# A change to a kernel

A Trainium2 kernel in raw Bass. Each change is traced through the code before it is run; then its result is given, and at the end why.

## The inputs

From the reference program:

~~~python
kernel_name = 'mk_adaln_d1_jaxref_r8_a5ae19'
~~~

The reference program's inputs, by name, type and shape:

~~~text
L0_attn_x: float32 [2, 1024, 128]
L0_attn_in_proj_f: float32 [512, 128]
L0_attn_conv_w_f: float32 [256, 4]
L0_attn_conv_b_f: float32 [256]
L0_attn_x_proj_f: float32 [96, 256]
L0_attn_dt_w_f: float32 [256, 64]
L0_attn_dt_b_f: float32 [256]
L0_attn_A_log_f: float32 [256, 16]
L0_attn_D_f: float32 [256]
L0_attn_out_proj_f: float32 [128, 256]
L0_attn_in_proj_b: float32 [512, 128]
L0_attn_conv_w_b: float32 [256, 4]
L0_attn_conv_b_b: float32 [256]
L0_attn_x_proj_b: float32 [96, 256]
L0_attn_dt_w_b: float32 [256, 64]
L0_attn_dt_b_b: float32 [256]
L0_attn_A_log_b: float32 [256, 16]
L0_attn_D_b: float32 [256]
L0_attn_out_proj_b: float32 [128, 256]
L0_attn_ln_w: float32 [128]
L0_attn_ln_b: float32 [128]
L0_ffn_Wg: float32 [8, 128]
L0_ffn_W1: float32 [8, 128, 512]
L0_ffn_b1: float32 [8, 512]
L0_ffn_W2: float32 [8, 512, 128]
L0_ffn_b2: float32 [8, 128]
L0_c: float32 [2, 128]
L0_wmod: float32 [128, 768]
~~~

## The kernel

This version passes the check below. Parts that the changes do not touch are left out, as marked.

~~~python
import numpy as np
import concourse.bass as bass
from concourse import mybir
from contextlib import ExitStack
NB, L, D = 2, 1024, 128
DI, DS, DC, DR = 256, 16, 4, 64
E, TOPK, F = 8, 64, 512
P = 128
NH = DI // P
NBLK = L // P
CH = 512
NCH = L // CH
BPC = CH // P
# ... lines 14 to 16 left out
NT = NG * NH
PAD = DC - 1
FC = F // P
NPAIR = E // 2
EPS = 1e-5
# ... lines 22 to 34 stand in the diff
NORM_AT = {8: 0, 9: 1, 11: 2, 12: 3, 13: 4, 14: 5, 15: 6, 30: 7}
POW_AT = (9, 15)
NORM_ITEM_AT = {("LT", 0): 0, ("LT", 1): 1, ("LG", 0): 3, ("ST", 0): 7, ("ST", 1): 8, ("PT", 0): 31}
SOFTMAX_AT, CHOOSE_AT, SLOTS_AT = 6, 10, 28
CHOOSE_STEPS = [t for t in range(CHOOSE_AT, SLOTS_AT) if t % 9 != 0]
assert len(CHOOSE_STEPS) == 2 * (TOPK // 8)
def parts_of(kind):
    return 4 if kind == "X" else 2
def schedule():
# ... lines 44 to 54 left out
        for it in items:
# ... lines 56 to 62 left out
    for k, j in LAST_ITEMS:
        t = min(t for t in range(3, NH * DS) if not parts[at + t])
        parts[at + t] += [((k, j, NU - 2), 0), ((k, j, NU - 2), 1)]
    ends = [[it for it, p in row if p == parts_of(it[0]) - 1] for row in parts]
# ... lines 67 to 72 stand in the diff
ORDER += [(k, j, NU - 1) for k, j in LAST_ITEMS] + [(k, j, 1) for k, j in NORM_ITEMS]
NUMBER = {it: n for n, it in enumerate(ORDER)}
NFIRST = len(FIRST_ITEMS)
BY_ACT = ("B", "DT", "DU", "YT", "LT")
BY_DVE = ("X", "Z", "BT", "O", "LG", "ST", "PT")
def count_of(it, kinds):
    return sum(o[0] in kinds for o in ORDER[:NUMBER[it] + 1])
# ... lines 80 to 84 left out
def build_block(nc, x_d, mod_d, wpack_d, bcast_d, dtw_d, w1_d, w2_d, crow_d, out_d):
# ... lines 86 to 90 left out
    with ctx:
        def sb(name, shape):
            return ctx.enter_context(nc.sbuf_tensor(name, shape, fp32))
        def pb(name, shape):
            return ctx.enter_context(nc.psum_tensor(name, shape, fp32))
        def sem(name):
            return ctx.enter_context(nc.semaphore(name))
        x = sb("x", [P, NB, NBLK, D])
        acc = sb("acc", [P, NB, NBLK, D])
        hT = sb("hT", [P, NB, L + 2 * PAD])
        wp = sb("wp", [P, WCOLS])
        bias3 = ctx.enter_context(nc.sbuf_tensor("bias3", [3, 2, NH, P], mybir.dt.bfloat16))
        ones3 = ctx.enter_context(nc.sbuf_tensor("ones3", [3, 1], mybir.dt.bfloat16))
        part16 = ctx.enter_context(nc.sbuf_tensor("part16", [P, 2, NBIAS], mybir.dt.bfloat16))
        part32 = sb("part32", [P, NBIAS, 3])
# ... lines 106 to 108 left out
        xc = [area1[:, p, 0] for p in range(2)]
        delta = [area1[:, p, 1] for p in range(2)]
# ... lines 111 to 116 left out
        th = sb("th", [P, CH])
# ... lines 118 to 120 left out
        area3 = sb("area3", [P, 6 + NH, L])
        hs = area3[:, 0:3, :]
        Cb = area3[:, 3:6, :]
        yg = area3[:, 6:6 + NH, :]
        du = yg
        wtap = sb("wtap", [P, 2, DC, DI])
        Aneg = sb("Aneg", [P, 2, NH, DS])
# ... lines 128 to 130 left out
        scT = sb("scT", [P, 4, NB])
        modT = sb("modT", [P, 6, NB])
        g0 = sb("g0", [P, NB, D])
        g1 = sb("g1", [P, NB, D])
        b2g = sb("b2g", [P, NB, E])
# ... lines 136 to 139 left out
        yT = pb("yT", [P, NH, NBLK, P])
        dBu = [pb(f"dBu{i}", [P, CH]) for i in range(3)]
        pro = pb("pro", [P, CH])
        def bank(it):
            n = NUMBER[it]
            if n >= NLAST:
                return [pro, dBu[1]][(n - NLAST) % 2]
            if n < NFIRST:
                return [pro, yT[:, 0, 0:BPC], yT[:, 0, BPC:NBLK], yT[:, 1, 0:BPC], yT[:, 1, BPC:NBLK]][n % 5]
# ... lines 149 to 158 stand in the diff
        xvar_ready = sem("xvar_ready")
        xrstd_ready = sem("xrstd_ready")
        tanhc_ready = sem("tanhc_ready")
        aexp_ready = sem("aexp_ready")
        siluc_ready = sem("siluc_ready")
        mod_ready = sem("mod_ready")
        gab_ready = sem("gab_ready")
        modt_ready = sem("modt_ready")
        xn_ready = sem("xn_ready")
        xn_turned = sem("xn_turned")
# ... lines 169 to 174 stand in the diff
        pro_ready = sem("pro_ready")
        item_act = sem("item_act")
        item_dve = sem("item_dve")
        tanh_ready = sem("tanh_ready")
        delta_ready = sem("delta_ready")
        du_ready = sem("du_ready")
        c_stored = sem("c_stored")
        cb_ready = [sem(f"cb_ready{i}") for i in range(3)]
        da_ready = sem("da_ready")
# ... lines 184 to 219 left out
        def w(name, n=None):
            return wp[:, WAT[name]:WAT[name] + (dict(WPARTS)[name] if n is None else n)]
# ... lines 222 to 230 left out
        def wait_item(eng, *it):
            if it[0] in BY_ACT:
                eng.wait_ge(item_act, count_of(it, BY_ACT))
            else:
                eng.wait_ge(item_dve, count_of(it, BY_DVE))
        def chunks(u):
            return range(NCH) if u % 2 == 0 else range(NCH - 1, -1, -1)
        def wait_delta(eng, half, u):
            if u == 0:
# ... lines 240 to 252 stand in the diff
        cT, wmod = modp[:, 0:NB], modp[:, NB:NB + 6 * D]
        biasc = w("bias", NBIAS)
        b1c = w("b1").rearrange("p (e c) -> p e c", e=E)
        onehot = area1[:, :, :, :, :].rearrange("p a b c d -> p (a b c d)").rearrange(
# ... lines 257 to 259 left out
        w1s = dBuT[:, :, :, :].rearrange("p a b c -> p (a b c)").rearrange("p (e f) -> p e f", e=E)
# ... lines 261 to 284 left out
        gtmp = th[:, 3 * P:3 * P + NB * NPAIR * E].rearrange("p (b q e) -> p b q e", b=NB, q=NPAIR)
        top8 = sb("top8", [E, TOPK // 8, 8])
        block = ctx.enter_context(nc.Block())
        @block.sync
        def _(sp):
            def load_x(b):
                sp.dma_start(x[:, b], x_d[b].rearrange("(n p) d -> p n d", p=P)).then_inc(s_x, 16)
# ... lines 292 to 298 stand in the diff
            sp.wait_ge(s_x, 16)
            load_x(1)
            for g in range(NG):
                u, s = divmod(g, DS)
                if s == 0:
                    wait_item(sp, "B", 1, u)
                    sp.dma_start(crow_d[u], xdbl[DR + DS:XD, :]).then_inc(c_stored, 16)
                    sp.wait_ge(c_stored, 16 * (u + 1))
                if g >= 3:
                    sp.wait_ge(hc_done, NH * (g - 2))
                if g == NG - DS // 2:
                    wait_item(sp, "X", 3, NU - 1)
                    sp.wait_ge(var_ready, 2)
                    wait_item(sp, "LG", 0, 0)
                    for dst, lo, hi in ((w2a, 0, 4), (w2b, 4, 6), (w2c, 6, 8)):
                        sp.dma_start(dst, w2_d[lo:hi].rearrange("e (c p) h -> p e c h", p=P)).then_inc(s_w2, 16)
                sp.dma_start(Cb[:, g % 3, :], crow_d[u, s:s + 1, :].partition_broadcast(P)).then_inc(cb_ready[g % 3], 16)
            sp.wait_ge(dbu_ready, NCH * NT)
            sp.dma_start(w1s, w1_d.rearrange("e h f -> h e f")).then_inc(s_w1, 16)
            for b in range(NB):
                for c in range(NCH):
                    ns = slice(c * BPC, (c + 1) * BPC)
                    sp.wait_ge(x2_ready, NCH * b + c + 1)
                    sp.dma_start(out_d[b].rearrange("(n p) d -> p n d", p=P)[:, ns, :], x[:, b, ns, :]).then_inc(s_out, 16)
            sp.wait_ge(s_out, 16 * NB * NCH)
        @block.gpsimd
        def _(g_):
# ... lines 326 to 329 left out
            g_.memset(hT[:, :, :], 0.0).then_inc(s_c, 1)
# ... lines 331 to 337 left out
            g_.affine_select(out=emask[0:64, :, :], in_=emask[0:64, :, :], compare_op=ALU.not_equal, fill=1.0,
                             base=0, pattern=[[-2, NPAIR], [1, E]], channel_multiplier=0).then_inc(s_c, 1)
            g_.wait_ge(s_c, 9)
            g_.affine_select(out=emask[64:P, :, :], in_=emask[64:P, :, :], compare_op=ALU.not_equal, fill=1.0,
                             base=-1, pattern=[[-2, NPAIR], [1, E]], channel_multiplier=0).then_inc(s_c, 1)
# ... lines 343 to 347 left out
            def pool_du(half, u):
                _, _, par = unit(u)
                wait_delta(g_, half, u)
                for c in range(NCH):
                    wait_item(g_, "X", half * NCH + c, u)
                g_.tensor_tensor(du[:, half, :], delta[par][:, half, :], xc[par][:, half, :],
                                 ALU.mult).then_inc(du_ready, 1)
            pows = [0]
            def rstd_pow(b):
                pows[0] += 1
# ... lines 358 to 365 stand in the diff
                    pool_du(product_at(e), e // (DS * NH) + 1)
                g_.wait_ge(scan_done, NCH * (e + 1))
                g_.wait_ge(cb_ready[g % 3], 16 * (g // 3 + 1))
                if e >= 3:
                    g_.wait_ge(yacc_done, e - 2)
                g_.tensor_tensor(hc[:, e % 3, :], hs[:, e % 3, :], Cb[:, g % 3, :], ALU.mult).then_inc(hc_done, 1)
# ... lines 372 to 379 left out
        def _(act):
            cnt = [0]
            def then_wait(ins):
                cnt[0] += 1
                ins.then_inc(act_step, 1)
# ... lines 385 to 391 stand in the diff
            act.wait_ge(s_c, 10)
            def modulate(b):
                act.wait_ge(xn_turned, b + 1)
                for c in range(NCH):
                    src = yT[:, 0, c * BPC:(c + 1) * BPC].rearrange("p n t -> p (n t)") if b == 0 else dBu[1 + c][:, :]
                    last = nc.scalar.activation(hT[:, b, PAD + c * CH:PAD + (c + 1) * CH], src, ACT.Identity,
                                                bias=modT[:, 0, b:b + 1], scale=modT[:, 1, b:b + 1])
                last.then_inc(ht_ready, 1)
            modulate(0)
            def item_a(kind, j, u):
                b, dr, par = unit(u)
                it = (kind, j, u)
                src = flat(bank(it))
                half, c = divmod(j, NCH)
# ... lines 406 to 414 stand in the diff
                    nc.scalar.activation(xdbl[:, j * CH:(j + 1) * CH], src[0:XD, :], ACT.Copy).then_inc(item_act, 1)
                elif kind == "DT":
                    dst, func = (delta[par], ACT.Softplus) if u == 0 else (pre, ACT.Identity)
                    nc.scalar.activation(dst[:, half, c * CH:(c + 1) * CH], src, func,
                                         bias=dtb(dr, half)).then_inc(item_act, 1)
                elif kind == "DU":
                    nc.scalar.activation(duT[par][:, c * BPC:(c + 1) * BPC, half * P:(half + 1) * P],
                                         src.rearrange("p (n d) -> p n d", n=BPC), ACT.Copy).then_inc(item_act, 1)
                elif kind == "LT":
                    nc.scalar.activation(lnT[:, u, j * CH:(j + 1) * CH], src, ACT.Identity, bias=modT[:, 3, u:u + 1],
                                         scale=modT[:, 4, u:u + 1]).then_inc(item_act, 1)
                elif kind == "YT":
                    nc.scalar.activation(yg[:, half, c * CH:(c + 1) * CH], src, ACT.Copy).then_inc(item_act, 1)
            def softplus(u):
                _, _, par = unit(u)
                wait_item(act, "DT", NH * NCH - 1, u)
                for half in range(NH):
                    nc.scalar.activation(delta[par][:, half, :], pre[:, half, :], ACT.Softplus).then_inc(delta_ready, 1)
            def exp_tile(e):
                u, s, half = e // (DS * NH), e // NH % DS, e % NH
                _, dr, par = unit(u)
                if s == 0:
                    wait_delta(act, half, u)
                if e >= 3:
                    act.wait_ge(scan_done, NCH * (e - 2))
                nc.scalar.activation(dA[:, e % 3, :], delta[par][:, half, :], ACT.Exp,
                                     scale=Aneg[:, dr, half, s:s + 1]).then_inc(da_ready, 1)
            def scale_block(g, n):
                u, s = divmod(g, DS)
                _, _, par = unit(u)
                return nc.scalar.activation(dBuT[:, g % 2, n, :], duT[par][:, n, :], ACT.Copy,
                                            scale=bT[:, par, n, s:s + 1])
            def scale_blocks(g, ns):
                u = g // DS
                if g % DS == 0:
                    wait_item(act, "DU", 3, u)
                    wait_item(act, "BT", 0, u)
                if g >= 2:
                    act.wait_ge(dbu_ready, NCH * NH * (g - 1))
                for n in ns:
                    last = scale_block(g, n)
                if n == NBLK - 1:
                    last.then_inc(dbut_ready, 1)
            def logits_exp(b):
# ... lines 459 to 471 stand in the diff
            scale_blocks(1, low)
            for e in range(NT):
                g, half = divmod(e, NH)
                if e + 1 < NT:
                    exp_tile(e + 1)
# ... lines 477 to 493 left out
            def gathered_tokens(b):
                act.wait_ge(gathered, b + 1)
                nc.scalar.activation(exT[:, b, :], dBu[0][:, :], ACT.Identity,
                                     bias=modT[:, 3, b:b + 1], scale=modT[:, 4, b:b + 1]).then_inc(ext_ready, 1)
# ... lines 498 to 505 left out
            def keep_down(b, q):
                act.wait_ge(down_ready, b * NPAIR + q + 1)
                for e in (2 * q, 2 * q + 1):
                    last = nc.scalar.activation(eoT[:, e, :], down_bank(q)[:, e % 2 * TOPK:(e % 2 + 1) * TOPK], ACT.Identity,
                                                bias=b2g[:, b, e:e + 1], scale=modT[:, 5, b:b + 1])
# ... lines 511 to 523 left out
            def keep_eo(b, q):
                act.wait_ge(gcol_ready, 1)
                act.wait_ge(eo_turned, b * NPAIR + q + 1)
                nc.scalar.activation(eo[:, b, q, :], down_bank(q)[:, P:2 * P], ACT.Copy,
                                     scale=gcol[:, b, q:q + 1]).then_inc(eo_ready, 1)
# ... lines 529 to 550 left out
        def _(dve):
            cnt = [0]
            def step(ins):
                cnt[0] += 1
                ins.then_inc(dve_step, 1)
                dve.wait_ge(dve_step, cnt[0])
            def x_stats(b):
                rows = range(b * NBLK, (b + 1) * NBLK)
                rs = slice(b * NBLK, (b + 1) * NBLK)
                dve.wait_ge(s_x, 16 * (b + 1))
                for n in rows:
                    last = nc.vector.bn_stats(st[:, n, :], x[:, b, n % NBLK, :])
                step(last)
                for n in rows:
                    last = nc.vector.bn_aggr(mv[:, n, :], st[:, n, :])
                step(last)
                nc.vector.tensor_scalar(rstd[:, rs], mv[:, rs, 1], EPS, None, ALU.add).then_inc(xvar_ready, 1)
            def x_norm(b):
                dve.wait_ge(xrstd_ready, b + 1)
                for n in range(NBLK):
                    r = b * NBLK + n
                    last = nc.vector.tensor_scalar(acc[:, b, n, :], x[:, b, n, :], mv[:, r, 0:1], rstd[:, r:r + 1],
                                                   ALU.subtract, ALU.mult)
                last.then_inc(xn_ready, 1)
            x_stats(0)
            dve.wait_ge(s_m, 16)
            dve.wait_ge(tanhc_ready, 1)
            step(nc.vector.tensor_scalar(scT[:, 1, :], cT, 0.5, None, ALU.mult))
            step(nc.vector.scalar_tensor_tensor(scT[:, 2, :], scT[:, 0, :], 1.0, scT[:, 1, :], ALU.add, ALU.mult))
            for b in range(NB):
# ... lines 581 to 607 stand in the diff
                nc.vector.tensor_scalar(Aneg[:, :, :, :], Aneg[:, :, :, :], -1.0, None, ALU.mult)
                dve.wait_ge(s_c, 10)
                for dr in range(2):
# ... lines 611 to 625 stand in the diff
                    ga = gtemp[:, 0, b * D:(b + 1) * D]
                    nc.vector.tensor_tensor(g1[:, b, :], ga, lnw, ALU.mult)
# ... lines 628 to 638 stand in the diff
                src = flat(bank(it))
# ... lines 640 to 651 stand in the diff
                                          src[:, 0:NBLK * 2 * DS].rearrange("p (n s) -> p n s", n=NBLK)[:, :, 0:DS]
                                          ).then_inc(item_dve, 1)
                elif kind == "LG":
                    rs = slice(u * NBLK, (u + 1) * NBLK)
                    logits = src[:, 0:NBLK * E].rearrange("p (r e) -> p r e", e=E)
                    dve.wait_ge(pro_ready, NUMBER[it] + 1)
                    step(nc.vector.tensor_reduce(lmax[:, rs], logits, AX.X, ALU.max))
                    nc.vector.tensor_tensor(lg[:, rs, :], logits, lmax[:, rs].unsqueeze(2).to_broadcast([P, NBLK, E]),
                                            ALU.subtract).then_inc(item_dve, 1)
                elif kind == "ST":
                    dve.wait_ge(pro_ready, NUMBER[it] + 1)
                    nc.vector.tensor_copy(smT[:, j * CH:(j + 1) * CH], src[0:E, :]).then_inc(item_dve, 1)
                elif kind == "PT":
                    dve.wait_ge(pro_ready, NUMBER[it] + 1)
                    nc.vector.tensor_copy(posT[:, u].rearrange("p n e -> p (n e)"), src[:, 0:NBLK * E]).then_inc(item_dve, 1)
                elif kind == "O":
                    dst = acc[:, b, j * BPC:(j + 1) * BPC, :].rearrange("p n d -> p (n d)")
                    dve.wait_ge(pro_ready, NUMBER[it] + 1)
                    if dr == 0:
                        nc.vector.tensor_copy(dst, src).then_inc(item_dve, 1)
                    else:
                        nc.vector.tensor_tensor(dst, src, dst, ALU.add).then_inc(item_dve, 1)
            def norm_stage(b, stage):
                rows = range(b * NBLK, (b + 1) * NBLK)
                rs = slice(b * NBLK, (b + 1) * NBLK)
                src = acc if stage < 5 else x
# ... lines 678 to 683 left out
                elif stage in (1, 6):
# ... lines 685 to 687 left out
                    nc.vector.tensor_scalar(rstd[:, rs], mv[:, rs, 1], EPS, None, ALU.add).then_inc(var_ready, 1)
# ... lines 689 to 705 left out
            def scan_chunk(e, i):
# ... lines 707 to 716 left out
                if u % 2 == 0:
                    init = hs[:, e % 3, lo - 1:lo] if i else 0.0
                    nc.vector.tensor_tensor_scan(hs[:, e % 3, lo:hi], dA[:, e % 3, lo:hi], dBu[q % 3][:, :],
                                                 init, ALU.mult, ALU.add).then_inc(scan_done, 1)
                else:
                    init = hs[:, e % 3, hi:hi + 1] if i else 0.0
                    nc.vector.tensor_tensor_scan(hs[:, e % 3, lo:hi][:, ::-1], dA[:, e % 3, lo:hi][:, ::-1],
                                                 dBu[q % 3][:, ::-1], init, ALU.mult, ALU.add).then_inc(scan_done, 1)
            def gate(u, half):
                _, _, par = unit(u)
# ... lines 727 to 729 left out
                nc.vector.tensor_tensor(at, yT[:, half], at, ALU.mult).then_inc(gate_done, 1)
            def softmax(b):
# ... lines 732 to 735 left out
                nc.vector.tensor_tensor(sm[:, b], lg[:, rs, :], lsum[:, rs].unsqueeze(2).to_broadcast([P, NBLK, E]),
                                        ALU.mult).then_inc(sm_ready, 1)
            def choose(b, k):
                r, marking = divmod(k, 2)
                src = smT if r == 0 else smW[b]
# ... lines 741 to 746 left out
            def slots(b, stage):
# ... lines 748 to 752 left out
                else:
                    nc.vector.tensor_tensor(smW[b], smW[b], smT, ALU.mult).then_inc(pos_ready, 1)
# ... lines 755 to 761 left out
            def slots_shift(b):
# ... lines 763 to 765 left out
                nc.vector.tensor_tensor(slg[:, b], slogits, smax[:, b].unsqueeze(2).to_broadcast([P, NPAIR, E]),
                                        ALU.subtract).then_inc(slots_shifted, 1)
            def slots_weights(b):
# ... lines 769 to 772 left out
                step(nc.vector.tensor_reduce(gcol[:, b], gtmp[:, b], AX.X, ALU.add))
                ins = nc.vector.tensor_tensor(gcol[:, b], gcol[:, b], smax[:, b], ALU.mult)
                if b == 0:
                    ins.then_inc(gcol_ready, 1)
                else:
                    step(ins)
            def add_experts(b):
                for c in range(NCH):
# ... lines 781 to 798 stand in the diff
                scan_chunk(e, 0)
                if u > 0 and e % (NH * DS) in (1, 2):
                    gate(u - 1, e % (NH * DS) - 1)
# ... lines 802 to 807 stand in the diff
                    t = e % (NH * DS)
                    if t == SOFTMAX_AT:
                        softmax(0)
                    elif t in CHOOSE_STEPS:
                        choose(0, CHOOSE_STEPS.index(t))
                    elif SLOTS_AT <= t < SLOTS_AT + 3:
# ... lines 814 to 846 left out
            def keep_eo(b, q):
                dve.wait_ge(eo_turned, b * NPAIR + q + 1)
                nc.vector.tensor_scalar(eo[:, b, q, :], down_bank(q)[:, P:2 * P], gcol[:, b, q:q + 1], None,
                                        ALU.mult).then_inc(eo_ready, 1)
            for q in range(NPAIR):
                dve.wait_ge(turned, 2 * NPAIR + 2 * q + 2)
                nc.vector.tensor_copy(onehotT[:, 1, q, BPC:NBLK, :], yT[:, 1, BPC:NBLK]).then_inc(kept_dve, 1)
# ... lines 854 to 862 left out
        def _(pe):
            def mm(out, lhsT, rhs, start, stop):
                return nc.tensor.matmul(out, lhsT, rhs, start=start, stop=stop, skip_group_check=True)
            def turn(out, in_, start, idn=None):
                return nc.tensor.matmul(out, in_, ident[:, :] if idn is None else idn, start=start, stop=True,
                                        is_transpose=True, skip_group_check=True)
            pe.wait_ge(s_c, 10)
            pe.wait_ge(siluc_ready, 1)
            for j in range(6):
                last = mm(pro[:, NB * j:NB * (j + 1)], wmod[:, j * D:(j + 1) * D], scT[:, 2, :], True, True)
            last.then_inc(mod_ready, 1)
            def turn_xn(b):
                pe.wait_ge(xn_ready, b + 1)
                for n in range(NBLK):
                    dst = yT[:, 0, n, :] if b == 0 else dBu[1 + n // BPC][:, n % BPC * P:(n % BPC + 1) * P]
# ... lines 878 to 894 stand in the diff
                n_it = NUMBER[it]
                dst = flat(bank(it))
                half, c = divmod(j, NCH)
                if part == 0 and n_it >= 5:
                    wait_item(pe, *ORDER[n_it - (5 if n_it < NFIRST else 1 if n_it < NLAST + 1 else 2)])
                    if n_it == NFIRST:
                        for k in range(2, 6):
                            wait_item(pe, *ORDER[n_it - k])
                if kind == "X":
                    at = c * CH + (part if dr == 0 else 2 * PAD - part)
                    last = mm(dst, wtap[:, dr, part, half * P:(half + 1) * P], hT[:, b, at:at + CH], part == 0, False)
                    if part == DC - 1:
                        last = mm(dst, bias3[:, dr, half, :], ones3[:, 0:1].to_broadcast([3, CH]), False, True)
                elif kind == "Z":
                    at = PAD + (2 * j + part) * P
                    last = mm(dst[:, part * DI:(part + 1) * DI], hT[:, b, at:at + P], wz[:, dr, :], True, True)
# ... lines 911 to 917 stand in the diff
                    if part == 0:
                        wait_item(pe, "B", 1, u)
                    for n in range(part * BPC, (part + 1) * BPC):
                        last = turn(dst[:, n * 2 * DS:(n + 1) * 2 * DS], xdbl[DR:XD, n * P:(n + 1) * P], True,
                                    ident[DR:XD, DR:XD])
                elif kind == "DT":
                    at = c * CH + part * CH // 2
                    last = mm(dst[:, part * CH // 2:(part + 1) * CH // 2], dtw[:, dr, half * P:(half + 1) * P],
                              xdbl[0:DR, at:at + CH // 2], True, True)
                elif kind == "DU":
                    if part == 0:
                        pe.wait_ge(du_ready, NH * u + half + 1)
# ... lines 930 to 982 left out
            def y_start(u, half):
                _, dr, par = unit(u)
                if u > 0:
                    pe.wait_ge(gate_done, NH * (u - 1) + half + 1)
                for n in range(NBLK):
                    mm(yT[:, half, n, :], xc[par][:, half, n * P:(n + 1) * P], dskip[:, dr, half, :],
                       n % BPC == 0, True)
            def y_add(e):
                half = e % NH
                pe.wait_ge(hc_done, e + 1)
                for n in range(NBLK):
# ... lines 994 to 1008 stand in the diff
                u, t = divmod(e, DS * NH)
                for i in range(NCH):
                    if e + 1 < NT:
                        dbu_chunk(e + 1, i)
# ... lines 1013 to 1105 left out
            pe.wait_ge(scan_done, NCH * NT)
# ... lines 1107 to 1131 left out
def kernel(**inputs):
# ... lines 1133 to 1135 left out
    def both(name, lay):
        return [lay(a[f"L0_attn_{name}_{d}"]) for d in "fb"]
    def halves(m):
        return m.reshape(NH, P, -1).transpose(1, 0, 2).reshape(P, -1)
    wpack = np.concatenate(
        both("A_log", halves) + both("D", halves)
# ... lines 1142 to 1148 stand in the diff
              "wpack_in": wpack, "bcast_in": bcast, "dtw_in": dtw,
              "w1_in": a["L0_ffn_W1"], "w2_in": a["L0_ffn_W2"]}
    arrays = {k: np.ascontiguousarray(v) for k, v in arrays.items()}
    nc = bacc.Bacc("TRN2", target_bir_lowering=False, num_devices=1)
    aps = [nc.dram_tensor(k, v.shape, mybir.dt.from_np(v.dtype), kind="ExternalInput").ap() for k, v in arrays.items()]
    crow = nc.dram_tensor("c_rows", (NU, DS, L), mybir.dt.float32, kind="Internal").ap()
    out = nc.dram_tensor("out", (NB, L, D), mybir.dt.float32, kind="ExternalOutput").ap()
# ... lines 1156 to 1158 left out
~~~

## The check

Each version is built for the chip and then run in the instruction-level simulator with its race detector on. The run must end, and the outputs must be finite and agree with the reference within bounds. A version can fail by a data race, a semaphore race, a deadlock, NaN or inf, wrong values, a read of memory that it has not written, or a refusal by the build. The simulator fills memory that was never written with NaN and refuses most reads of bytes that still belong to an earlier tile.

## Change 1, to the kernel above

~~~diff
--- before.py
+++ after.py
@@ -22,13 +22,13 @@
 NBIAS = 2 * NH
 WPARTS = [("a_log", 2 * NH * DS), ("dskip", 2 * NH),
           ("in_x", 2 * DI), ("in_z", 2 * DI), ("xproj", 2 * NH * XD), ("outproj", 2 * NH * D),
-          ("wg", E), ("b1", E * FC), ("b2", E), ("bias", 2 * NBIAS)]
+          ("wg", E), ("b1", E * FC), ("b2", E), ("bias", 2 * NBIAS), ("convc", 2 * NH * DC)]
 WAT, WCOLS = {}, 0
 for _name, _n in WPARTS:
     WAT[_name] = WCOLS
     WCOLS += _n
 CONVW_COLS = 2 * DC * DI
-FIRST_ITEMS = ([("X", 0), ("X", 2), ("X", 1), ("X", 3), ("B", 0), ("B", 1), ("BT", 0)]
+FIRST_ITEMS = ([("B", 0), ("B", 1), ("BT", 0)]
                + [("DT", j) for j in range(4)] + [("DU", j) for j in range(4)])
 LAST_ITEMS = [("YT", j) for j in range(4)] + [("O", j) for j in range(2)]
 NORM_ITEMS = [("LT", 0), ("LT", 1), ("LG", 0), ("ST", 0), ("ST", 1), ("PT", 0)]
@@ -67,6 +67,7 @@
     return parts, [row[0] if row else None for row in ends]
 PARTS, ENDS = schedule()
 SP_AT = 22
+GATES_AT, ADD_LN_AT = 9, (11, 13)
 ORDER = [(k, j, 0) for k, j in FIRST_ITEMS]
 ORDER += [it for it in ENDS if it is not None]
 NLAST = len(ORDER)
@@ -149,10 +150,14 @@
             return pro
         def flat(b):
             return b[:, :] if len(b.shape) == 2 else b.rearrange("p n t -> p (n t)")
-        def th_of(it):
-            return th[:, :] if NUMBER[it] >= NFIRST else hs[:, 0, (NUMBER[it] % 2) * CH:(NUMBER[it] % 2 + 1) * CH]
+        def wait_x(eng, half, c, u):
+            if u == 0:
+                eng.wait_ge(x0_ready, half + 1)
+            else:
+                wait_item(eng, "X", half * NCH + c, u)
         s_x = sem("x_loaded")
         s_w = sem("weights_loaded")
+        s_cw = sem("conv_rows_loaded")
         s_m = sem("modulation_loaded")
         s_v = sem("ln_and_dt_weights_loaded")
         s_c = sem("consts_ready")
@@ -169,6 +174,13 @@
         ht_ready = sem("ht_ready")
         parts_ready = sem("bias_parts_ready")
         parts_turned = sem("bias_parts_turned")
+        xh_ready = sem("first_projection_ready")
+        acc0_ready = sem("first_tap_ready")
+        taps_ready = sem("first_taps_ready")
+        th0_ready = sem("first_tanh_ready")
+        x0_ready = sem("first_x_ready")
+        scaled_ready = sem("scaled_bias_ready")
+        others_ready = sem("other_weights_ready")
         weights_ready = sem("weights_ready")
         bias_ready = sem("bias_ready")
         gab_kept = sem("gab_kept")
@@ -240,13 +252,17 @@
                 wait_item(eng, "DT", half * NCH + NCH - 1, 0)
             else:
                 eng.wait_ge(delta_ready, NH * (u - 1) + half + 1)
+        def xh(half):
+            return yT[:, half].rearrange("p n t -> p (n t)")
         inx = w("in_x").rearrange("p (d c) -> p d c", d=2)
         wz = w("in_z").rearrange("p (d c) -> p d c", d=2)
         xproj = w("xproj").rearrange("p (d h c) -> p d h c", d=2, h=NH)
         outproj = w("outproj").rearrange("p (d h c) -> p d h c", d=2, h=NH)
         convrow = hc[:, 0:2, :].rearrange("p a b -> p (a b)")
         convw = convrow.rearrange("p (d k c) -> p d k c", d=2, k=DC)
-        gtemp = area3[:, 1, 0:3 * NB * D].rearrange("p (i s) -> p i s", i=3)
+        gtemp = acc[:, 1, 0:3 * NB, :].rearrange("p n d -> p (n d)").rearrange("p (i s) -> p i s", i=3)
+        convc = w("convc").rearrange("p (d h k) -> p d h k", d=2, h=NH)
+        th0 = [hs[:, 0, :], hs[:, 2, :]]
         scB = area3[:, 5, 0:NB * P].rearrange("p (b d) -> p b d", b=NB)
         lnw, lnb = lnv[:, 0, :], lnv[:, 1, :]
         modp = area3[:, 4, 0:NB + 6 * D]
@@ -292,7 +308,7 @@
             load_x(0)
             sp.dma_start(modp, mod_d).then_inc(s_m, 16)
             sp.dma_start(wp[:, :], wpack_d).then_inc(s_w, 16)
-            sp.dma_start(convrow, bcast_d[0:CONVW_COLS].partition_broadcast(P)).then_inc(s_w, 16)
+            sp.dma_start(convrow, bcast_d[0:CONVW_COLS].partition_broadcast(P)).then_inc(s_cw, 16)
             sp.dma_start(lnv[:, :, :].rearrange("p a b -> p (a b)"),
                          bcast_d[CONVW_COLS:CONVW_COLS + 2 * D].partition_broadcast(P)).then_inc(s_v, 16)
             sp.dma_start(dtw[:, :, :], dtw_d).then_inc(s_v, 16)
@@ -358,8 +374,6 @@
                 g_.wait_ge(var_ready, pows[0])
                 rs = slice(b * NBLK, (b + 1) * NBLK)
                 g_.tensor_tensor(rstd[:, rs], rstd[:, rs], mhalf[:, rs], ALU.pow).then_inc(rstd_ready, 1)
-            for half in range(NH):
-                pool_du(half, 0)
             for e in range(NT):
                 g = e // NH
                 if product_at(e) is not None:
@@ -385,7 +399,7 @@
                 act.wait_ge(act_step, cnt[0])
             act.wait_ge(s_m, 16)
             nc.scalar.activation(scT[:, 0, :], cT, ACT.Tanh, scale=0.5).then_inc(tanhc_ready, 1)
-            act.wait_ge(s_w, 32)
+            act.wait_ge(s_w, 16)
             nc.scalar.activation(Aneg[:, :, :, :].rearrange("p a b c -> p (a b c)"), w("a_log"),
                                  ACT.Exp).then_inc(aexp_ready, 1)
             act.wait_ge(modt_ready, 1)
@@ -406,9 +420,7 @@
                 if kind not in ("BT", "O", "LG", "ST", "PT"):
                     act.wait_ge(pro_ready, NUMBER[it] + 1)
                 if kind in ("X", "Z"):
-                    if it in ORDER[2:NFIRST]:
-                        wait_item(act, *ORDER[NUMBER[it] - 2])
-                    nc.scalar.activation(th_of(it), src, ACT.Tanh).then_inc(tanh_ready, 1)
+                    nc.scalar.activation(th[:, :], src, ACT.Tanh).then_inc(tanh_ready, 1)
                 elif kind == "B":
                     if u > 0:
                         act.wait_ge(c_stored, 16 * u)
@@ -459,13 +471,20 @@
                 wait_item(act, "LG", 0, b)
                 rs = slice(b * NBLK, (b + 1) * NBLK)
                 nc.scalar.activation(lg[:, rs, :], lg[:, rs, :], ACT.Exp).then_inc(exp_ready, 1)
+            act.wait_ge(scaled_ready, 1)
+            for half in range(NH):
+                act.wait_ge(xh_ready, half + 1)
+                nc.scalar.activation(xc[0][:, half, :], xh(half), ACT.Identity, bias=biasc[:, half:half + 1],
+                                     scale=convc[:, 0, half, DC - 1:DC]).then_inc(acc0_ready, 1)
+            for half in range(NH):
+                act.wait_ge(taps_ready, half + 1)
+                nc.scalar.activation(th0[half], xc[0][:, half, :], ACT.Tanh).then_inc(th0_ready, 1)
+            nc.scalar.preload_act_table(ACT.Softplus)
             for k, j in FIRST_ITEMS:
-                if (k, j) == ("B", 0):
+                if (k, j) == ("DU", 0):
+                    act.wait_ge(others_ready, 1)
+                    exp_tile(0)
                     modulate(1)
-                if (k, j) == ("DU", 0):
-                    exp_tile(0)
-                if (k, j) == ("BT", 0):
-                    nc.scalar.preload_act_table(ACT.Softplus)
                 item_a(k, j, 0)
             low, high = range(NBLK // 2), range(NBLK // 2, NBLK)
             scale_blocks(0, range(NBLK))
@@ -581,27 +600,50 @@
                 last = nc.vector.tensor_copy(scB[:, b, :], scT[:, 2, b:b + 1].to_broadcast([P, P]))
             last.then_inc(siluc_ready, 1)
             x_norm(0)
-            dve.wait_ge(s_w, 32)
+            dve.wait_ge(s_w, 16)
+            nc.vector.tensor_scalar(convc, convc, 0.5, None, ALU.mult)
             step(nc.vector.tensor_scalar(biasc, biasc, 0.5, None, ALU.mult))
-            step(nc.vector.tensor_copy(part16[:, 0, :], biasc))
-            step(nc.vector.tensor_copy(part32[:, :, 0], part16[:, 0, :]))
-            step(nc.vector.tensor_tensor(part32[:, :, 2], biasc, part32[:, :, 0], ALU.subtract))
-            step(nc.vector.tensor_copy(part16[:, 1, :], part32[:, :, 2]))
-            step(nc.vector.tensor_copy(part32[:, :, 1], part16[:, 1, :]))
-            nc.vector.tensor_tensor(part32[:, :, 2], part32[:, :, 2], part32[:, :, 1],
-                                    ALU.subtract).then_inc(parts_ready, 1)
             dve.wait_ge(mod_ready, 1)
             step(nc.vector.tensor_copy(modT[:, :, :], pro[:, 0:6 * NB].rearrange("p (j b) -> p j b", j=6)))
             nc.vector.tensor_scalar(modT[:, 1, :], modT[:, 1, :], 1.0, None, ALU.add)
             nc.vector.tensor_scalar(modT[:, 4, :], modT[:, 4, :], 1.0, None, ALU.add).then_inc(modt_ready, 1)
-            for dr in range(2):
-                for k in range(DC):
-                    last = nc.vector.scalar_tensor_tensor(wtap[:, dr, k, :], convw[:, dr, k, :], 0.5, inx[:, dr, :],
-                                                          ALU.mult, ALU.mult)
-            last.then_inc(weights_ready, 1)
-            dve.wait_ge(parts_turned, 1)
-            nc.vector.tensor_copy(bias3[:, :, :, :].rearrange("p d h c -> p (d h c)"),
-                                  dBu[1][0:3, :]).then_inc(bias_ready, 1)
+            nc.vector.tensor_copy(part16[:, 0, :], biasc).then_inc(scaled_ready, 1)
+            def first_taps(half):
+                dve.wait_ge(acc0_ready, half + 1)
+                for k in range(DC - 2, -1, -1):
+                    back = DC - 1 - k
+                    ins = nc.vector.scalar_tensor_tensor(xc[0][:, half, back:L], xh(half)[:, 0:L - back],
+                                                         convc[:, 0, half, k:k + 1], xc[0][:, half, back:L],
+                                                         ALU.mult, ALU.add)
+                    if k:
+                        step(ins)
+                    else:
+                        ins.then_inc(taps_ready, 1)
+            def first_x(half):
+                dve.wait_ge(th0_ready, half + 1)
+                nc.vector.scalar_tensor_tensor(xc[0][:, half, :], th0[half], 1.0, xc[0][:, half, :],
+                                               ALU.add, ALU.mult).then_inc(x0_ready, 1)
+            def first_du(half):
+                wait_delta(dve, half, 0)
+                nc.vector.tensor_tensor(du[:, half, :], delta[0][:, half, :], xc[0][:, half, :],
+                                        ALU.mult).then_inc(du_ready, 1)
+            def bias_parts():
+                step(nc.vector.tensor_copy(part32[:, :, 0], part16[:, 0, :]))
+                step(nc.vector.tensor_tensor(part32[:, :, 2], biasc, part32[:, :, 0], ALU.subtract))
+                step(nc.vector.tensor_copy(part16[:, 1, :], part32[:, :, 2]))
+                step(nc.vector.tensor_copy(part32[:, :, 1], part16[:, 1, :]))
+                nc.vector.tensor_tensor(part32[:, :, 2], part32[:, :, 2], part32[:, :, 1],
+                                        ALU.subtract).then_inc(parts_ready, 1)
+            def tap_weights():
+                dve.wait_ge(s_cw, 16)
+                for dr in range(2):
+                    for k in range(DC):
+                        last = nc.vector.scalar_tensor_tensor(wtap[:, dr, k, :], convw[:, dr, k, :], 0.5, inx[:, dr, :],
+                                                              ALU.mult, ALU.mult)
+                last.then_inc(weights_ready, 1)
+                dve.wait_ge(parts_turned, 1)
+                nc.vector.tensor_copy(bias3[:, :, :, :].rearrange("p d h c -> p (d h c)"),
+                                      dBu[1][0:3, :]).then_inc(bias_ready, 1)
             def other_weights():
                 nc.vector.tensor_scalar(wz, wz, 0.5, None, ALU.mult)
                 dve.wait_ge(aexp_ready, 1)
@@ -611,15 +653,13 @@
                     for half in range(NH):
                         at = WAT["dskip"] + dr * NH + half
                         last = nc.vector.tensor_scalar(dskip[:, dr, half, :], ident[:, :], wp[:, at:at + 1], None, ALU.mult)
-                last.then_inc(weights_ready, 1)
+                last.then_inc(others_ready, 1)
             def clamp_gate(out, g, sign, size):
                 step(nc.vector.tensor_scalar(sign, g, 0.0, 2.0, ALU.is_ge, ALU.mult))
                 step(nc.vector.scalar_tensor_tensor(size, g, -1.0, g, ALU.mult, ALU.max))
                 step(nc.vector.tensor_scalar(size, size, 0.25, None, ALU.max))
                 step(nc.vector.scalar_tensor_tensor(out, sign, -1.0, size, ALU.add, ALU.mult))
             def gates():
-                dve.wait_ge(gab_ready, 1)
-                step(nc.vector.tensor_copy(gtemp[:, 0, :], dBu[0][:, 0:NB * D]))
                 clamp_gate(gtemp[:, 0, :], gtemp[:, 0, :], gtemp[:, 1, :], gtemp[:, 2, :])
                 dve.wait_ge(s_v, 32)
                 for b in range(NB):
@@ -628,11 +668,9 @@
                     step(nc.vector.tensor_tensor(g0[:, b, :], ga, lnb, ALU.mult))
                 clamp_gate(modT[:, 5, :], modT[:, 5, :], scT[:, 0, :], scT[:, 1, :])
                 for b in range(NB):
-                    last = nc.vector.tensor_scalar(b2g[:, b, :], w("b2"), modT[:, 5, b:b + 1], None, ALU.mult)
-                last.then_inc(gab_kept, 1)
-            def add_ln_b():
-                for b in range(NB):
-                    step(nc.vector.tensor_tensor(x[:, b], x[:, b], g0[:, b:b + 1, :].to_broadcast([P, NBLK, D]), ALU.add))
+                    nc.vector.tensor_scalar(b2g[:, b, :], w("b2"), modT[:, 5, b:b + 1], None, ALU.mult)
+            def add_ln_b(b):
+                step(nc.vector.tensor_tensor(x[:, b], x[:, b], g0[:, b:b + 1, :].to_broadcast([P, NBLK, D]), ALU.add))
             def item_v(kind, j, u):
                 b, dr, par = unit(u)
                 it = (kind, j, u)
@@ -640,12 +678,12 @@
                 half, c = divmod(j, NCH)
                 if kind == "X":
                     dve.wait_ge(tanh_ready, count_of(it, ("X", "Z")))
-                    nc.vector.scalar_tensor_tensor(xc[par][:, half, c * CH:(c + 1) * CH], th_of(it), 1.0, src,
+                    nc.vector.scalar_tensor_tensor(xc[par][:, half, c * CH:(c + 1) * CH], th[:, :], 1.0, src,
                                                    ALU.add, ALU.mult).then_inc(item_dve, 1)
                 elif kind == "Z":
                     dve.wait_ge(tanh_ready, count_of(it, ("X", "Z")))
                     nc.vector.scalar_tensor_tensor(gz[par][:, 2 * j:2 * j + 2, :].rearrange("p n d -> p (n d)"),
-                                                   th_of(it), 1.0, src, ALU.add, ALU.mult).then_inc(item_dve, 1)
+                                                   th[:, :], 1.0, src, ALU.add, ALU.mult).then_inc(item_dve, 1)
                 elif kind == "BT":
                     dve.wait_ge(pro_ready, NUMBER[it] + 1)
                     nc.vector.tensor_copy(bT[:, par, :, :],
@@ -781,18 +819,22 @@
                     dve.wait_ge(scattered, NCH * b + c + 1)
                     ns = slice(c * BPC, (c + 1) * BPC)
                     nc.vector.tensor_tensor(x[:, b, ns, :], yT[:, 0, ns, :], x[:, b, ns, :], ALU.add).then_inc(x2_ready, 1)
-            for k, j in FIRST_ITEMS:
-                if (k, j) == ("DU", 0):
-                    add_ln_b()
-                item_v(k, j, 0)
-                if (k, j) == ("X", 0):
-                    x_stats(1)
-                elif (k, j) == ("X", 2):
-                    x_norm(1)
-                elif (k, j) == ("X", 1):
-                    gates()
-                elif (k, j) == ("X", 3):
-                    other_weights()
+            first_taps(0)
+            first_taps(1)
+            first_x(0)
+            first_x(1)
+            other_weights()
+            x_stats(1)
+            x_norm(1)
+            item_v("BT", 0, 0)
+            for half in range(NH):
+                first_du(half)
+            bias_parts()
+            tap_weights()
+            dve.wait_ge(gab_ready, 1)
+            dve.wait_ge(xn_turned, 2)
+            step(nc.vector.tensor_copy(gtemp[:, 0, :], dBu[0][:, 0:NB * D]))
+            nc.vector.tensor_copy(scT[:, 3, :], modT[:, 5, :]).then_inc(gab_kept, 1)
             for e in range(NT):
                 g, half = divmod(e, NH)
                 u, s = divmod(g, DS)
@@ -802,6 +844,10 @@
                 if e and ENDS[e - 1] is not None:
                     item_v(*ENDS[e - 1])
                 scan_chunk(e, 1)
+                if e == GATES_AT:
+                    gates()
+                if e in ADD_LN_AT:
+                    add_ln_b(ADD_LN_AT.index(e))
                 if e - NH * DS * (NU - 2) in NORM_AT:
                     norm_stage(0, NORM_AT[e - NH * DS * (NU - 2)])
                 if u == NU - 1:
@@ -878,17 +924,21 @@
                     last = turn(dst, acc[:, b, n, :], True)
                 last.then_inc(xn_turned, 1)
             turn_xn(0)
-            pe.wait_ge(parts_ready, 1)
-            for k in range(NBIAS):
-                last = turn(dBu[1][0:3, k * P:(k + 1) * P], part32[:, k, :], True)
-            last.then_inc(parts_turned, 1)
+            pe.wait_ge(s_w, 16)
+            pe.wait_ge(ht_ready, 1)
+            for half in range(NH):
+                for c in range(NCH):
+                    last = mm(xh(half)[:, c * CH:(c + 1) * CH], inx[:, 0, half * P:(half + 1) * P],
+                              hT[:, 0, PAD + c * CH:PAD + (c + 1) * CH], True, True)
+                last.then_inc(xh_ready, 1)
             for b in range(NB):
                 last = mm(dBu[0][:, b * D:(b + 1) * D], scB[:, b, :], wmod[:, 2 * D:3 * D], True, True)
             last.then_inc(gab_ready, 1)
-            pe.wait_ge(ht_ready, 1)
-            pe.wait_ge(bias_ready, 1)
-            pe.wait_ge(weights_ready, 1)
-            pe.wait_ge(modt_ready, 1)
+            def turn_parts():
+                pe.wait_ge(parts_ready, 1)
+                for k in range(NBIAS):
+                    last = turn(dBu[1][0:3, k * P:(k + 1) * P], part32[:, k, :], True)
+                last.then_inc(parts_turned, 1)
             def item_t(it, part):
                 kind, j, u = it
                 b, dr, par = unit(u)
@@ -911,7 +961,7 @@
                 elif kind == "B":
                     if part == 0:
                         for h in range(NH):
-                            wait_item(pe, "X", h * NCH + j, u)
+                            wait_x(pe, h, j, u)
                     last = mm(dst[0:XD, :], xproj[:, dr, part, :], xc[par][:, part, j * CH:(j + 1) * CH],
                               part == 0, part == NH - 1)
                 elif kind == "BT":
@@ -994,15 +1044,18 @@
                     last = turn(yT[:, half, n, :], hc[:, e % 3, n * P:(n + 1) * P], False)
                 last.then_inc(yacc_done, 1)
             for k, j in FIRST_ITEMS:
-                if (k, j) == ("B", 0):
-                    turn_xn(1)
-                    pe.wait_ge(weights_ready, 2)
+                if (k, j) == ("DT", 0):
                     pe.wait_ge(s_v, 32)
                 if (k, j) == ("DU", 0):
-                    pe.wait_ge(gab_kept, 1)
-                    pe.wait_ge(ht_ready, 2)
+                    turn_xn(1)
                 for part in range(parts_of(k)):
                     item_t((k, j, 0), part)
+            pe.wait_ge(ht_ready, 2)
+            turn_parts()
+            pe.wait_ge(bias_ready, 1)
+            pe.wait_ge(weights_ready, 1)
+            pe.wait_ge(others_ready, 1)
+            pe.wait_ge(gab_kept, 1)
             for i in range(NCH):
                 dbu_chunk(0, i)
             for e in range(NT):
@@ -1142,7 +1195,7 @@
         + both("in_proj", lambda m: m[:DI].T) + both("in_proj", lambda m: m[DI:].T)
         + both("x_proj", lambda m: halves(m.T)) + both("out_proj", lambda m: halves(m.T))
         + [a["L0_ffn_Wg"].T, a["L0_ffn_b1"].reshape(E, FC, P).transpose(2, 0, 1).reshape(P, -1), a["L0_ffn_b2"].T]
-        + both("conv_b", halves) + both("dt_b", halves), axis=1)
+        + both("conv_b", halves) + both("dt_b", halves) + both("conv_w", halves), axis=1)
     bcast = np.concatenate(both("conv_w", lambda m: m.T.reshape(-1)) + [a["L0_attn_ln_w"], a["L0_attn_ln_b"]])
     dtw = np.stack(both("dt_w", lambda m: m.T), axis=1)
     arrays = {"x_in": a["L0_attn_x"], "mod_in": np.concatenate([a["L0_c"].T, a["L0_wmod"]], axis=1),
~~~

### Trace

1. Inventory, in diff order.
 - WPARTS gains `("convc", 2 * NH * DC)`, 16 columns (64 bytes per partition). FIRST_ITEMS drops the four X items and keeps 11.
 - GATES_AT is 9 and ADD_LN_AT is (11, 13).
 - `th_of` goes; `wait_x` comes. New semaphores: s_cw, xh_ready, acc0_ready, taps_ready, th0_ready, x0_ready, scaled_ready, others_ready.
 - `xh(half)` views two yT banks. `gtemp` moves from area3[:, 1] to acc[:, 1, 0:6]. `th0` is hs[:, 0] and hs[:, 2].
 - SP: the convrow DMA signals s_cw. Pool: the unit 0 `pool_du` goes.
 - ACT: s_w wait 16; first-tap Identity, tanh, and a moved `modulate(1)`.
 - DVE: first_taps, first_x, first_du, bias_parts, tap_weights; gates and add_ln_b move into the e loop.
 - PE: xh matmuls, `turn_parts`, moved waits. Host: conv_w appended to wpack.

2. Weight layout. `halves` turns a DI-by-DC array into [128, 2*4]; two directions give 16 columns, in order (d h k). That equals the new WPARTS width and the rearrange. The old `m.T.reshape(-1)` with "(d k c)" agrees that conv_w is DI by DC. The bias columns keep their place. Closed.

3. Does the arithmetic agree with the old convolution? Old X at dr=0 read `hT[:, b, at:at + CH]` with at = c*CH + part, so tap 3 is the present token and tap k lies 3-k back. New: ACT writes tap 3 plus bias; k=2,1,0 add `xh(half)[:, 0:L - back]` into `xc[0][:, half, back:L]` with back=1,2,3. The omitted leading tokens are the old zero padding. `convc` and `biasc` are both halved, so xc holds x/2, and (tanh(x/2)+1)*x/2 is the old form. Projection and per-channel convolution commute. Closed.

4. Startup on PE. `turn_xn(0)` puts x in yT[:, 0]; `modulate(0)` reads it. Can xh(0) overwrite it too early? `pe.wait_ge(ht_ready, 1)` precedes the matmuls. Each matmul fills 512 fp32, one bank, with start=True. The weights are in wp, guarded by `pe.wait_ge(s_w, 16)`, and only one DMA now signals s_w, so 16 means landed.

5. Scalars. ACT reads biasc and convc after `scaled_ready`. That increment sits on the part16 copy, a later DVE instruction than both scalings; the Trainium skill says the VectorE queue is strict FIFO, and biasc is additionally stepped. DVE itself next reads convc after acc0_ready, which follows scaled_ready. `bias_parts` reads part16 after the same chain. Closed.

6. First taps, half 0. ACT writes xc[0][:, 0] from two banks and sets acc0_ready=1; DVE waits 1, then k=2 and k=1 each `step`, and k=0 sets taps_ready. The in-place operand is at identical addresses, with only xh in PSUM, so one PSUM tensor input. ACT reads xh(1) meanwhile: other banks. ACT writes th0[0], sets th0_ready; first_x(0) waits 1 and sets x0_ready=1. Half 1 repeats with 2. No engine waits on a later instruction of its own chain.

7. Banks of first items. n=0 B0 pro, 1 B1 yT[0] low, 2 BT yT[0] high, 3 DT0 and 4 DT1 yT[1], 5 DT2 pro, 6 DT3 yT[0] low, 7 DU0 yT[0] high, 8 and 9 yT[1], 10 DU3 pro. Can B1 overwrite xh(0) while it is read? B0 and B1 part 0 call `wait_x` for both halves, that is x0_ready 2, after every xh reader. pro's modT copy on DVE precedes x0_ready as well. For n>=5 PE waits item n-5, the same bank's last user: n=7 waits BT on item_dve, n=10 waits DT2. At n=11 it waits 10, then 9 to 6. Closed.

8. DT reads xdbl with no wait of its own in the printed branch; BT part 0 waits `"B", 1, u` earlier on PE. Closed by that line.

9. `th` now serves every remaining X and Z. Could a tanh overwrite a live one? From NFIRST on PE waits item n-1 before writing item n, and tanh waits pro_ready n+1, so the former reader is done. With first X items gone, `count_of(it, ("X","Z"))` and tanh_ready both start at zero.

10. du_ready has two incrementing engines now. DVE adds 1 and 2 for unit 0; Pool adds from unit 1. May Pool's increment meet PE's wait for 1? Pool's unit 1 call waits X of unit 1 on item_dve, which DVE raises after first_du in queue order. Ordered. first_du(0) waits DT1 and (1) waits DT3, and du goes to PE by du_ready. No X key of unit 0 remains in the printed waits; Pool's loop passes `e // (DS * NH) + 1`.

11. Deadlock trial. PE after DT3: `turn_xn(1)` needs xn_ready 2; DVE gives it after other_weights (aexp_ready, s_c), x_stats(1) and Pool's rstd, before waiting for BT. ACT after DT3 waits others_ready (already given), exp_tile(0), then xn_turned 2 and modulate(1). DVE runs BT, both first_du, bias_parts, tap_weights, and stops at parts_turned. PE finishes DU (du_ready 2, ACT evictions), passes ht_ready 2, and runs turn_parts. DVE then copies bias3 and keeps gab; PE passes bias_ready, weights_ready, others_ready, gab_kept. No cycle.

12. dBu banks. turn_xn(1) writes dBu[1] and dBu[2]; ht_ready 2 closes ACT's reads before turn_parts reuses dBu[1]. dBu[0] holds gab until the gtemp copy, and dbu_chunk(0) follows gab_kept. bias_ready closes dBu[1] as well.

13. SBUF aliases. gtemp in acc[:, 1] is written after `dve.wait_ge(xn_turned, 2)`, so the transposes have read it. At e=9, 11, 13 only unit 0 is running (32 tiles per unit); its output items belong to a later stretch, and acc is otherwise next used by DVE itself, behind the `step` waits in gates. th0 in hs is read by first_x before the scan writes hs, with DVE's `step` waits in x_stats(1) and bias_parts between. The Cb DMAs over modp and scB follow item B1, whose matmul follows gab on PE, and the Trainium skill states that matmuls complete in program order. convrow sits in hc[:, 0:2]; Pool first writes hc after scan_done, which DVE raises after tap_weights. hc's own declaration lies in left-out lines, but it is live beside dA, dBuT and duT.

14. Late gates. g0 is built at e=9 and added to x at 11 and 13, after x_stats and x_norm; the norm stages start at e=64+8. modT[:, 5] and b2g are read by ACT only in the expert part, after many DVE signals. scT[:, 3] exists in [P, 4, NB]. x_norm(1) needs the raw x[:, 1], and runs before the loop. Closed.

15. yT reuse by y_start: its call lies in left-out lines. The loop is preceded by dbu_chunk(0, i), whose operand dBuT is written after ACT's DU evictions, and PE waits others_ready for dskip. Nothing printed contradicts this.

16. Weighing. No fault followed from the printed lines. The riskiest new access is xh in all four yT banks, which first items 1 to 4 overwrite; `wait_x` at x0_ready 2 closes it. Next is du_ready from two engines, closed by the item_dve wait. A pass is forecast, with remaining doubt in left-out aliases and waits.

Verdict before the run: it passes the check (chance of passing: 84 in 100).

### Result

The version passed the check.

## Why change 1 passed

A near version failed with a data race:

~~~text
RaceCondition: Single-core race (core 0)
READ(Aneg) without proper synchronization with prior op WRITE(Aneg) which is DVE instruction #45, but this READ is only synchronized with DVE instructions through #43.
Prior Instruction I-2112 : DVE TensorScalarPtr wait:S[aexp_ready]>=1 out=[dt.float32@Aneg_set:[[64, 128], [1, 64]]] in=[dt.float32@Aneg_set:[[64, 128], [1, 64]], -1] op0=AluOpType.mult reverse0=False op1=AluOpType.bypass reverse1=False apply_transpose=False is_tensor_scalar_addr=False is_scalar_tensor_tensor=False is_tensor_tensor_scan=False negate_second_output=False 
[cut]
~~~

From that version to this one:

~~~diff
--- before.py
+++ after.py
@@ -181,4 +181,5 @@
         x0_ready = sem("first_x_ready")
         scaled_ready = sem("scaled_bias_ready")
+        others_ready = sem("other_weights_ready")
         weights_ready = sem("weights_ready")
         bias_ready = sem("bias_ready")
@@ -482,4 +483,5 @@
             for k, j in FIRST_ITEMS:
                 if (k, j) == ("DU", 0):
+                    act.wait_ge(others_ready, 1)
                     exp_tile(0)
                     modulate(1)
@@ -652,5 +654,5 @@
                         at = WAT["dskip"] + dr * NH + half
                         last = nc.vector.tensor_scalar(dskip[:, dr, half, :], ident[:, :], wp[:, at:at + 1], None, ALU.mult)
-                last.then_inc(weights_ready, 1)
+                last.then_inc(others_ready, 1)
             def clamp_gate(out, g, sign, size):
                 step(nc.vector.tensor_scalar(sign, g, 0.0, 2.0, ALU.is_ge, ALU.mult))
@@ -1052,5 +1054,6 @@
             turn_parts()
             pe.wait_ge(bias_ready, 1)
-            pe.wait_ge(weights_ready, 2)
+            pe.wait_ge(weights_ready, 1)
+            pe.wait_ge(others_ready, 1)
             pe.wait_ge(gab_kept, 1)
             for i in range(NCH):
~~~

The change moves PE's `weights_ready` wait behind the first items, so that wait no longer orders ACT's `exp_tile(0)` after `other_weights`. `exp_tile(0)` reads `Aneg` as its scale, and `other_weights` rewrites `Aneg` on DVE with a -1.0 multiply behind `aexp_ready`. For unit 0 the other waits of `exp_tile(0)` do not cover that write: `wait_delta` at u == 0 waits only on DT items, which ACT itself completes, and `e >= 3` is false.

`act.wait_ge(others_ready, 1)`, placed before `exp_tile(0)`, closes it. The increment sits on the last `dskip` instruction, later on the DVE queue than the `Aneg` multiply; the Trainium skill states that VectorE's queue is strict FIFO.

The near version had no such line. Its message names READ(Aneg) against DVE instruction #45, the TensorScalarPtr that waits on aexp_ready, with the reader synchronized only through #43. The reader is cut off, but counting the DVE instructions makes #43 `first_x(1)`, the last one that ACT's `pro_ready` waits reach before `exp_tile(0)`; every later tile follows `modulate(1)`, whose `xn_turned` wait lies behind `other_weights`. Its `other_weights` raised `weights_ready`, shared with `tap_weights`, and only PE waited on that, for 2. In the earlier kernel, ACT's `pro_ready` wait for item B 0 followed PE's `pe.wait_ge(weights_ready, 2)`, which ordered ACT after `other_weights`.

The deciding rule, that a read needs synchronization reaching another engine's earlier write, comes from the message.

On a chip. No chip run of this version is shown, and a pass in the simulator leaves that open.

The trace in hindsight. The forecast was right, but the trace did not isolate the `Aneg` read. Step 11 mentions "ACT after DT3 waits others_ready (already given), exp_tile(0)" only while hunting a deadlock, and step 16 ranks xh and du_ready as the riskiest, so the place that failed in the near version was never tested as a race.

Unsupported: step 11's "(already given)". ACT's path to DT3 needs only x0_ready, and `other_weights` comes after that on DVE, so nothing but the wait itself puts others_ready before `exp_tile(0)`; the deadlock argument does not need those words. Too broad: step 9's "From NFIRST on PE waits item n-1". Past n = NLAST, PE waits item n-2, but no X or Z item lies there, so the conclusion stands.

Steps 13 and 15 rested on left-out lines: hc's declaration, the call of `y_start`. The pass settles those doubts for the simulator only.

To carry over. When a change drops or moves a wait during kernel start-up, list every table rewritten in place on one engine (here `Aneg`) and find, for its first reader on another engine, the wait that reaches the rewriting instruction.
